# First full version of the cross-attention and FP6 feed-forward kernel in raw Bass, with hand-placed semaphores on all five engines

A Trainium2 kernel in raw Bass, reviewed for correctness before it was run.

## The reference

~~~python
import numpy as np
import jax
import jax.numpy as jnp
def _softmax(x, axis=-1):
    return jax.nn.softmax(x, axis=axis)
def _gelu(x):
    return jax.nn.gelu(x, approximate=True)
def _silu(x):
    return jax.nn.silu(x)
def _sigmoid(x):
    return jax.nn.sigmoid(x)
def _layernorm(x, axis=-1, eps=1e-05):
    m = jnp.mean(x, axis=axis, keepdims=True)
    v = jnp.var(x, axis=axis, keepdims=True)
    return (x - m) / jnp.sqrt(v + eps)
def _scatter_add(tgt, idx, src, axis=0):
    return tgt.at[idx].add(src)
def _segment_sum(src, seg, n):
    return jax.ops.segment_sum(src, seg, n)
kernel_name = 'mk_xattn_ffn_d1_seqx_r2_d97cf2'
def setup_inputs(seed: int=0):
    np.random.seed(seed)
    _w = jnp.asarray
    def _rec_inputs():
        import jax
        import jax.numpy as jnp
        _rk = jax.random.key(seed)
        x = -0.0005207 + 1.001 * jax.random.normal(jax.random.fold_in(_rk, 1), (8, 1024, 512), jnp.float32)
        _lenS = 1024 - jax.random.randint(jax.random.fold_in(_rk, 7), (8,), 0, max(1, 1024 // 4) + 1, jnp.int32)
        _lenS2 = 2048 - jax.random.randint(jax.random.fold_in(_rk, 8), (8,), 0, max(1, 2048 // 4) + 1, jnp.int32)
        _ctx_1024P = jax.random.normal(jax.random.fold_in(_rk, 11), (8, 16, 512), jnp.float32)
        _ctx_1024c = jax.random.dirichlet(jax.random.fold_in(_rk, 511), 0.3 * jnp.ones((16,), jnp.float32), (8, 2048))
        _ctx_1024t = jnp.einsum('bsk,bkd->bsd', _ctx_1024c, _ctx_1024P)
        _ctx_1024t = _ctx_1024t * jax.lax.rsqrt(jnp.mean(jnp.square(_ctx_1024t)) + 1e-12) * 0.953939
        ctx_1024 = 2.81802e-05 + 1.00001 * (_ctx_1024t + 0.3 * jax.random.normal(jax.random.fold_in(_rk, 611), (8, 2048, 512), jnp.float32))
        _validS = jnp.arange(1024)[None, :] < _lenS[:, None]
        _validS2 = jnp.arange(2048)[None, :] < _lenS2[:, None]
        _causal = jnp.tril(jnp.ones((1024, 1024), dtype=bool))
        mask_BxS2_bf1 = jnp.ones((8, 2048), dtype=bool)
        return (x, ctx_1024, mask_BxS2_bf1)
    x, ctx_1024, mask_BxS2_bf1 = _rec_inputs()
    def _L0_xattn_setup():
        import jax, jax.numpy as jnp
        import numpy as np
        EMB = 512
        HEADS = 16
        HEAD_DIM = EMB // HEADS
        EPS = 1e-05
        def _layer_norm(x, gamma, beta):
            m = jnp.mean(x, axis=-1, keepdims=True)
            v = jnp.mean(jnp.square(x - m), axis=-1, keepdims=True)
            return (x - m) / jnp.sqrt(v + EPS) * gamma + beta
        key = jax.random.key(seed)
        ks = jax.random.split(key, 8)
        B, Tx, Tc = (2, 512, 4096)
        scale = 1.0 / np.sqrt(EMB)
        return {'x': jax.random.normal(ks[0], (B, Tx, EMB), dtype=jnp.float32), 'context': jax.random.normal(ks[1], (B, Tc, EMB), dtype=jnp.float32), 'context_mask': jnp.ones((B, Tc), dtype=bool), 'Wq': jax.random.normal(ks[2], (EMB, EMB), dtype=jnp.float32) * scale, 'Wk': jax.random.normal(ks[3], (EMB, EMB), dtype=jnp.float32) * scale, 'Wv': jax.random.normal(ks[4], (EMB, EMB), dtype=jnp.float32) * scale, 'Wo': jax.random.normal(ks[5], (EMB, EMB), dtype=jnp.float32) * scale, 'bo': jnp.zeros((EMB,), dtype=jnp.float32), 'g1': jnp.ones((EMB,), dtype=jnp.float32), 'b1': jnp.zeros((EMB,), dtype=jnp.float32), 'g2': jnp.ones((EMB,), dtype=jnp.float32), 'b2': jnp.zeros((EMB,), dtype=jnp.float32)}
    _L0_xattn_all = _L0_xattn_setup()
    _L0_xattn_in = {k: v for k, v in _L0_xattn_all.items() if k in ('Wq', 'Wk', 'Wv', 'Wo', 'bo', 'g1', 'b1', 'g2', 'b2')}
    del _L0_xattn_all
    def _L0_ffn_setup():
        import jax, jax.numpy as jnp
        import numpy as np
        BLOCK_SIZE = 32
        FP6_E2M3_MAX = 7.5
        def _build_fp6_e2m3_grid():
            vals = set()
            for bits in range(64):
                s = bits >> 5 & 1
                e = bits >> 3 & 3
                m = bits & 7
                v = m / 8.0 if e == 0 else (1.0 + m / 8.0) * 2.0 ** (e - 1)
                vals.add(-v if s else v)
            return np.array(sorted(vals), dtype=np.float32)
        _GRID = jnp.asarray(_build_fp6_e2m3_grid())
        def _nearest_on_grid(x, grid):
            idx = jnp.clip(jnp.searchsorted(grid, x), 0, grid.shape[0] - 1)
            idx_lo = jnp.maximum(idx - 1, 0)
            v_hi = grid[idx]
            v_lo = grid[idx_lo]
            return jnp.where(jnp.abs(x - v_lo) <= jnp.abs(x - v_hi), v_lo, v_hi)
        def _mx_quantize(t, eps=1e-30):
            rows, K = t.shape
            blocks = t.reshape(rows, K // BLOCK_SIZE, BLOCK_SIZE)
            scales = jnp.maximum(jnp.max(jnp.abs(blocks), axis=-1) / FP6_E2M3_MAX, eps)
            q = _nearest_on_grid(blocks / scales[..., None], _GRID)
            return (q, scales)
        key = jax.random.key(seed)
        k1, k2, k3 = jax.random.split(key, 3)
        x = jax.random.normal(k1, (8, 4096, 512), dtype=jnp.float32)
        weight = jax.random.normal(k2, (512, 512), dtype=jnp.float32) * 0.02
        bias = jax.random.normal(k3, (512,), dtype=jnp.float32) * 0.02
        return {'x': x, 'weight': weight, 'bias': bias}
    _L0_ffn_all = _L0_ffn_setup()
    _L0_ffn_in = {k: v for k, v in _L0_ffn_all.items() if k in ('weight', 'bias')}
    del _L0_ffn_all
    return {'x': x, 'ctx_1024': ctx_1024, 'mask_BxS2_bf1': mask_BxS2_bf1, 'L0_xattn_Wq': _L0_xattn_in['Wq'], 'L0_xattn_Wk': _L0_xattn_in['Wk'], 'L0_xattn_Wv': _L0_xattn_in['Wv'], 'L0_xattn_Wo': _L0_xattn_in['Wo'], 'L0_xattn_bo': _L0_xattn_in['bo'], 'L0_xattn_g1': _L0_xattn_in['g1'], 'L0_xattn_b1': _L0_xattn_in['b1'], 'L0_xattn_g2': _L0_xattn_in['g2'], 'L0_xattn_b2': _L0_xattn_in['b2'], 'L0_ffn_weight': _L0_ffn_in['weight'], 'L0_ffn_bias': _L0_ffn_in['bias']}
def reference(x, ctx_1024, mask_BxS2_bf1, L0_xattn_Wq, L0_xattn_Wk, L0_xattn_Wv, L0_xattn_Wo, L0_xattn_bo, L0_xattn_g1, L0_xattn_b1, L0_xattn_g2, L0_xattn_b2, L0_ffn_weight, L0_ffn_bias):
    import jax
    import jax.numpy as jnp
    def _L0_xattn_ref(x, context, context_mask, Wq, Wk, Wv, Wo, bo, g1, b1, g2, b2):
        import jax, jax.numpy as jnp
        import numpy as np
        EMB = 512
        HEADS = 16
        HEAD_DIM = EMB // HEADS
        EPS = 1e-05
        def _layer_norm(x, gamma, beta):
            m = jnp.mean(x, axis=-1, keepdims=True)
            v = jnp.mean(jnp.square(x - m), axis=-1, keepdims=True)
            return (x - m) / jnp.sqrt(v + EPS) * gamma + beta
        B, Tx, C = x.shape
        Tc = context.shape[1]
        xn = _layer_norm(x, g1, b1)
        cn = _layer_norm(context, g2, b2)
        q = (xn @ Wq.T).reshape(B, Tx, HEADS, HEAD_DIM)
        k = (cn @ Wk.T).reshape(B, Tc, HEADS, HEAD_DIM)
        v = (cn @ Wv.T).reshape(B, Tc, HEADS, HEAD_DIM)
        scores = jnp.einsum('bqhs,bkhs->bhqk', q, k) / np.sqrt(HEAD_DIM)
        scores = jnp.where(context_mask[:, None, None, :], scores, -jnp.inf)
        attn = jax.nn.softmax(scores, axis=-1)
        out = jnp.einsum('bhqk,bkhs->bqhs', attn, v).reshape(B, Tx, C)
        return out @ Wo.T + bo
    def _L0_ffn_ref(x, weight, bias):
        import jax, jax.numpy as jnp
        import numpy as np
        BLOCK_SIZE = 32
        FP6_E2M3_MAX = 7.5
        def _build_fp6_e2m3_grid():
            vals = set()
            for bits in range(64):
                s = bits >> 5 & 1
                e = bits >> 3 & 3
                m = bits & 7
                v = m / 8.0 if e == 0 else (1.0 + m / 8.0) * 2.0 ** (e - 1)
                vals.add(-v if s else v)
            return np.array(sorted(vals), dtype=np.float32)
        _GRID = jnp.asarray(_build_fp6_e2m3_grid())
        def _nearest_on_grid(x, grid):
            idx = jnp.clip(jnp.searchsorted(grid, x), 0, grid.shape[0] - 1)
            idx_lo = jnp.maximum(idx - 1, 0)
            v_hi = grid[idx]
            v_lo = grid[idx_lo]
            return jnp.where(jnp.abs(x - v_lo) <= jnp.abs(x - v_hi), v_lo, v_hi)
        def _mx_quantize(t, eps=1e-30):
            rows, K = t.shape
            blocks = t.reshape(rows, K // BLOCK_SIZE, BLOCK_SIZE)
            scales = jnp.maximum(jnp.max(jnp.abs(blocks), axis=-1) / FP6_E2M3_MAX, eps)
            q = _nearest_on_grid(blocks / scales[..., None], _GRID)
            return (q, scales)
        batch_shape = x.shape[:-1]
        in_features = x.shape[-1]
        x2 = x.astype(jnp.float32).reshape(-1, in_features)
        w2 = weight.astype(jnp.float32)
        xq, xs = _mx_quantize(x2)
        wq, ws = _mx_quantize(w2)
        xd = (xq * xs[..., None]).reshape(x2.shape)
        wd = (wq * ws[..., None]).reshape(w2.shape)
        out = xd @ wd.T + bias
        return out.reshape(*batch_shape, -1)
    x = x + _L0_xattn_ref(_layernorm(x, axis=-1), ctx_1024, mask_BxS2_bf1, L0_xattn_Wq, L0_xattn_Wk, L0_xattn_Wv, L0_xattn_Wo, L0_xattn_bo, L0_xattn_g1, L0_xattn_b1, L0_xattn_g2, L0_xattn_b2)
    x = x + _L0_ffn_ref(_layernorm(x, axis=-1), L0_ffn_weight, L0_ffn_bias)
    return x
_drawn_inputs = setup_inputs
def setup_inputs(seed=0):
    import zlib
    import numpy as np
    out = dict(_drawn_inputs(seed))
    spreads = {'L0_xattn_bo': (0.0, 0.1),
     'L0_xattn_g1': (1.0, 0.2),
     'L0_xattn_b1': (0.0, 0.452),
     'L0_xattn_g2': (1.0, 0.2),
     'L0_xattn_b2': (0.0, 0.1)}
    factors = {'L0_ffn_bias': 3.546}
    for name, (base, spread) in spreads.items():
        noise = np.random.default_rng([zlib.crc32(name.encode()), seed]).standard_normal(out[name].shape)
        drawn = base * np.exp(spread * noise) if base else spread * noise
        out[name] = jnp.asarray(drawn.astype(out[name].dtype))
    for name, factor in factors.items():
        out[name] = (out[name] * factor).astype(out[name].dtype)
    return out
~~~

## The kernel

A first version; none has passed the check yet.

The kernel normalises and projects each batch in 512-token chunks, and keeps keys and queries as stacked fp16 high and low parts with one mask row and one maximum row. Scores come out of a single 98-row matmul already shifted by the row maximum, so the scalar engine only applies the exponential. The row maxima of later units are computed while the current unit runs. The output projection, residual, layer norm and FP6 block quantisation (through an fp8 rounding at 1/64 scale) follow tile by tile, with SBUF regions reused between phases.

~~~python
from contextlib import ExitStack, contextmanager
import concourse.bass as bass
from concourse import mybir
F32, F16, F8, U8 = mybir.dt.float32, mybir.dt.float16, mybir.dt.float8e4, mybir.dt.uint8
ALU, ACT, AX = mybir.AluOpType, mybir.ActivationFunctionType, mybir.AxisListType
P = 128
HALF = 512
EPS = 1e-5
MASK_K = MASK_Q = 60000.0
MAX_SCALE = 256.0
BLOCK = 32
FP6_MAX, SCALE_MIN = 7.5, 1e-30
FP8_STEP = 64.0
class Chain:
    def __init__(self, eng, sem):
        self.eng, self.sem, self.base, self.n = eng, sem, 0, 0
    def did(self, ins):
        ins.then_inc(self.sem, 1)
        self.n += 1
    def settle(self):
        self.eng.wait_ge(self.sem, self.base + self.n)
    @contextmanager
    def loop(self, count, per):
        with self.eng.Fori(0, count) as i:
            base, n = self.base, self.n
            self.base, self.n = base + n + i * per, 0
            yield i
            assert self.n == per, (self.n, per)
            self.base, self.n = base, n + count * per
def build(nc, x, ctx_in, mask, wqT, wkT, wvT, woT, bo, affine_in, w, wb, out):
    B, T, D = x.shape
    C = ctx_in.shape[1]
    H, HD = 16, D // 16
    CC = D // P
    G = H * HD // P
    J = P // HD
    assert (T, C, D, CC, G, J) == (1024, 2048, 512, 4, 4, 4)
    KT = C // P
    NU = 2 * G
    QT = HALF // P
    CCH, XCH = C // HALF, T // HALF
    NCH = CCH + XCH
    NB = D // BLOCK
    SCALE = float(HD) ** -0.5
    TT = T // P
    mask_dram = nc.dram_tensor("mask_rows", [B, C], F16, kind="Internal").ap()
    with ExitStack() as es:
        sb = lambda name, shape, dt: es.enter_context(nc.sbuf_tensor(name, shape, dt))
        sem = lambda name: es.enter_context(nc.semaphore(name))
        KA = sb("keys_stacked", [P, H * C], F16)
        QA = sb("queries_stacked", [P, NU * J * HALF], F16)
        V = sb("values", [P, KT * D], F32)
        WQ, WK, WV, WO, WD = (sb(f"w{n}T", [P, CC, D], F32) for n in "qkvod")
        R = sb("region", [P, 8192], F32)
        T4 = [R[:, 2048 * i:2048 * i + 2048].rearrange("p (c t) -> p c t", c=CC) for i in range(2)]
        X4 = R[:, 4096:6144].rearrange("p (n d) -> p n d", n=4)
        KS = R[:, 6144:8192].bitcast(F16).rearrange("p (s g t) -> p s g t", s=2, g=G)
        PR = [R[:, 2048 * i:2048 * i + 2048].rearrange("p (j t) -> p j t", j=J) for i in range(2)]
        AO = R[:, 4096:8192]
        AOg = AO.rearrange("p (g t) -> p g t", g=G)
        X1 = R[:, 0:4096].rearrange("p (i d) -> p i d", i=TT)
        XD = [V[:, D * i:D * i + D] for i in range(2)]
        XDT = [V[:, D * (2 + i):D * (3 + i)].rearrange("p (c t) -> p c t", c=CC) for i in range(2)]
        RL = sb("row_sums_inverse", [P, HALF], F32)
        Y8 = RL[:, 0:P].bitcast(F8)
        VR = [sb(f"v_tile{i}", [P, P], F32) for i in range(2)]
        bo_all, wb_all = V[:, 4 * D:5 * D], V[:, 5 * D:6 * D]
        ident = sb("ident", [P, P], F32)
        ones = sb("ones", [P, HD], F32)
        zeros = sb("zeros", [HD, P], F16)
        affine = sb("affine", [P, 4, CC], F32)
        stats = sb("stats", [P, 4, 6], F32)
        mv = sb("mean_var", [P, 4, 2], F32)
        ve = sb("var_eps", [P, 4], F32)
        rs = sb("rstd", [P, 4], F32)
        mhalf = sb("minus_half", [P, 4], F32)
        mpart = sb("max_parts", [P, 2, J * QT, 2], F32)
        nmax = sb("minus_max", [P, 2, J * QT], F32)
        mT = [sb(f"max_rows{i}", [J * QT, P], F16) for i in range(2)]
        amax, qscale, inv64, scale64 = (sb(n, [P, NB], F32) for n in ("amax", "qscale", "inv64", "scale64"))
        PS = es.enter_context(nc.psum_tensor("banks", [P, 8, HALF], F32))
        MXB = [PS[:, 0:2, :], PS[:, 2:4, :]]
        STB = [PS[:, 4, :], PS[:, 5, :]]
        OB, LB = PS[:, 6, :], PS[:, 7, :]
        block_of = lambda c: PS[:, c, :]
        s_w = sem("weights_loaded")
        s_id = sem("ident_steps")
        s_cst = sem("constants_set")
        s_msk = sem("mask_steps")
        s_mdr = sem("mask_rows_stored")
        s_mk = sem("mask_row_loaded")
        s_x = sem("tokens_loaded")
        s_ve = sem("variance_ready")
        s_rs = sem("rstd_ready")
        s_nx = sem("tokens_normalised")
        s_tp = sem("transposed")
        s_te = sem("transposed_copied")
        s_pj = sem("projected")
        s_k1 = sem("high_part_written")
        s_k2 = sem("low_part_written")
        s_vv = sem("values_written")
        s_kd = sem("stacked_rows_stored")
        s_mxf = sem("max_scores_made")
        s_mxd = sem("max_scores_reduced")
        s_nm = sem("maxima_ready")
        s_mt = sem("maxima_transposed")
        s_mc = sem("maxima_copied")
        s_mr = sem("maxima_row_stored")
        s_st = sem("scores_made")
        s_ex = sem("exponentials_made")
        s_pv = sem("pv_steps_done")
        s_vr = sem("v_tile_copied")
        s_on = sem("unit_normalised")
        s_xl = sem("residual_loaded")
        s_xb = sem("residual_biased")
        s_op = sem("out_projected")
        s_x1 = sem("x1_made")
        s_nz = sem("x1_normalised")
        s_fb = sem("x1_biased")
        s_xd = sem("quantised")
        s_tt = sem("quantised_transposed")
        s_tc = sem("quantised_copied")
        s_ff = sem("ffn_done")
        s_y = sem("y_made")
        s_out = sem("out_stored")
        s_dve = sem("vector_chain")
        blk = es.enter_context(nc.Block())
        @blk.sync
        def _(e):
            e.dma_start(R[0:B, 0:C // 4].bitcast(U8), mask).then_inc(s_w, 16)
            for n, (dst, src) in enumerate(((WK, wkT), (WV, wvT), (WQ, wqT), (WO, woT))):
                e.dma_start(dst[:, :, :], src.rearrange("(c p) n -> p c n", p=P)).then_inc(s_w, 16)
            e.dma_start(affine[:, :, :], affine_in).then_inc(s_w, 16)
            e.dma_start(X4, w.rearrange("(n p) c -> p n c", p=P)).then_inc(s_w, 16)
            e.wait_ge(s_msk, 2)
            e.dma_start(mask_dram, R[0:B, 1024:1024 + C // 2].bitcast(F16)).then_inc(s_mdr, 16)
            e.wait_ge(s_mdr, 16)
            e.wait_ge(s_cst, 2)
            e.wait_ge(s_tt, 4)
            with e.Fori(0, B) as b:
                xb = x[bass.ds(b, 1)].rearrange("a (c n p) d -> p (a c) n d", p=P, n=4)
                cb = ctx_in[bass.ds(b, 1)].rearrange("a (c n p) d -> p (a c) n d", p=P, n=4)
                def load(src, first=False):
                    e.dma_start(X4, src).then_inc(s_x, 16)
                def stack(c):
                    e.wait_ge(s_k2, (b * NCH + c + 1) * G)
                    parts = (0, 0, 1) if c < CCH else (0, 1, 0)
                    for i, part in enumerate(parts):
                        for j in range(J):
                            rows = slice(HD * i, HD * i + HD)
                            dst = KAv[rows, :, j, c * HALF:c * HALF + HALF] if c < CCH else QAv[rows, :, c - CCH, j, :]
                            e.dma_start(dst, KS[HD * j:HD * j + HD, part, :, :]).then_inc(s_kd, 16)
                KAv = KA[:, :].rearrange("p (g j t) -> p g j t", g=G, j=J)
                QAv = QA[:, :].rearrange("p (g q j t) -> p g q j t", g=G, q=2, j=J)
                e.dma_start(KA[3 * HD:3 * HD + 1, :].rearrange("p (h t) -> p h t", h=H),
                            mask_dram[bass.ds(b, 1), :].rearrange("b (o t) -> b o t", o=1)
                            .broadcast_to([1, H, C])).then_inc(s_mk, 16)
                load(cb[:, 0])
                for c in range(NCH):
                    if c + 1 < NCH:
                        e.wait_ge(s_tp, b * (CC * NCH) + CC * (c + 1))
                        load(cb[:, c + 1] if c + 1 < CCH else xb[:, c + 1 - CCH])
                    stack(c)
                with e.Fori(0, NU // 2) as g:
                    for q in range(2):
                        e.wait_ge(s_mc, b * NU + 2 * g + q + 1)
                        e.dma_start(QA[3 * HD + 1:3 * HD + 2, bass.ds((2 * g + q) * J * HALF, J * HALF)]
                                    .rearrange("o (r p) -> o r p", p=P), mT[q][:, :]).then_inc(s_mr, 16)
                e.wait_ge(s_pv, b * (NU * KT) + NU * KT + 2)
                for row, src in ((bo_all, bo), (wb_all, wb)):
                    e.dma_start(row, src.rearrange("(a n) -> a n", a=1).broadcast_to([P, D])).then_inc(s_xl, 16)
                for h in range(2):
                    e.dma_start(X1[:, 4 * h:4 * h + 4, :], xb[:, h]).then_inc(s_xl, 16)
                ob = out[bass.ds(b, 1)].rearrange("a (i p) d -> p (a i) d", p=P)
                for i in range(TT):
                    e.wait_ge(s_y, b * TT + i + 1)
                    e.dma_start(ob[:, i, :], X1[:, i, :]).then_inc(s_out, 16)
                e.wait_ge(s_out, b * (16 * TT) + 16 * TT)
        @blk.gpsimd
        def _(e):
            e.memset(ident[:, :], 0.0).then_inc(s_id, 1)
            e.wait_ge(s_id, 1)
            e.affine_select(out=ident[:, :], in_=ident[:, :], compare_op=ALU.not_equal, fill=1.0, base=0,
                            pattern=[[-1, P]], channel_multiplier=1).then_inc(s_id, 1)
            e.memset(ones[:, :], 1.0).then_inc(s_pv, 2)
            e.memset(zeros[:, :], 0.0).then_inc(s_ex, 2)
            e.memset(mhalf[:, :], -0.5).then_inc(s_mxd, 2)
            e.wait_ge(s_mxd, 2)
            e.memset(KA[3 * HD:3 * HD + 2, :], MAX_SCALE).then_inc(s_cst, 1)
            e.wait_ge(s_cst, 1)
            e.memset(QA[3 * HD:3 * HD + 2, :], MASK_Q).then_inc(s_cst, 1)
            e.wait_ge(s_w, 16 * 7)
            e.tensor_copy(R[0:B, 2048:2048 + C], R[0:B, 0:C // 4].bitcast(U8)).then_inc(s_msk, 1)
            e.wait_ge(s_msk, 1)
            e.tensor_scalar(R[0:B, 1024:1024 + C // 2].bitcast(F16), R[0:B, 2048:2048 + C], MASK_K, -MASK_K,
                            ALU.mult, ALU.add).then_inc(s_msk, 1)
            def rstd(count, n=4):
                e.wait_ge(s_ve, count)
                e.tensor_tensor(rs[:, 0:n], ve[:, 0:n], mhalf[:, 0:n], ALU.pow).then_inc(s_rs, 1)
            per = CCH + 2 * XCH + TT
            with e.Fori(0, B) as b:
                with e.Fori(0, CCH + 2 * XCH) as c:
                    rstd(b * per + c + 1)
                e.wait_ge(s_vv, b * KT + KT)
                with e.Fori(0, G) as g:
                    for q in range(2):
                        with e.Fori(0, KT // 2) as k:
                            for u in range(2):
                                s = b * (NU * KT) + (2 * g + q) * KT + 2 * k + u
                                e.wait_ge(s_pv, s + 1)
                                e.tensor_copy(VR[u][:, :], V[:, bass.ds((2 * k + u) * D + g * P, P)]).then_inc(s_vr, 1)
                e.wait_ge(s_xl, b * 64 + 64)
                for i in range(TT + 1):
                    if i < TT:
                        e.tensor_tensor(X1[:, i, :], X1[:, i, :], bo_all, ALU.add).then_inc(s_xb, 1)
                        rstd(b * per + CCH + 2 * XCH + i + 1, 1)
                    if i > 0:
                        e.wait_ge(s_nz, b * TT + i)
                        e.tensor_tensor(X1[:, i - 1, :], X1[:, i - 1, :], wb_all, ALU.add).then_inc(s_fb, 1)
        @blk.vector
        def _(e):
            ch = Chain(e, s_dve)
            def norm_stats(tiles, n, count):
                for i, t in enumerate(tiles):
                    ch.did(e.bn_stats(stats[:, i, :], t))
                ch.settle()
                for i in range(n):
                    ch.did(e.bn_aggr(mv[:, i, :], stats[:, i, :]))
                ch.settle()
                e.tensor_scalar(ve[:, 0:n], mv[:, 0:n, 1], EPS, None, ALU.add).then_inc(s_ve, 1)
                e.wait_ge(s_rs, count)
            def centre(dst, src, i):
                return e.tensor_scalar(dst, src, mv[:, i, 0:1], rs[:, i:i + 1], ALU.subtract, ALU.mult)
            def fp6(t):
                tb = t.rearrange("p (k e) -> p k e", e=BLOCK)
                yb = Y8.rearrange("p (k e) -> p k e", e=BLOCK)
                ch.did(e.tensor_reduce(amax[:, :], tb, AX.X, ALU.max, apply_absolute_value=True))
                ch.settle()
                ch.did(e.tensor_scalar(qscale[:, :], amax[:, :], 1.0 / FP6_MAX, SCALE_MIN, ALU.mult, ALU.max))
                ch.settle()
                ch.did(e.reciprocal(inv64[:, :], qscale[:, :]))
                ch.did(e.tensor_scalar(scale64[:, :], qscale[:, :], FP8_STEP, None, ALU.mult))
                ch.settle()
                ch.did(e.tensor_scalar(inv64[:, :], inv64[:, :], 1.0 / FP8_STEP, None, ALU.mult))
                ch.settle()
                ch.did(e.tensor_tensor(yb, tb, inv64[:, :].rearrange("p (k o) -> p k o", o=1)
                                       .broadcast_to([P, NB, BLOCK]), ALU.mult, saturate=False))
                ch.settle()
                return e.tensor_tensor(tb, yb, scale64[:, :].rearrange("p (k o) -> p k o", o=1)
                                       .broadcast_to([P, NB, BLOCK]), ALU.mult)
            e.wait_ge(s_w, 16 * 7)
            for n in range(4):
                fp6(X4[:, n, :]).then_inc(s_xd, 1)
            per_norm, per_unit, per_tile = 8, 2, 8
            per_batch = CCH * per_norm + XCH * (2 * per_norm + 4) + NU * per_unit + TT * per_tile
            calls = CCH + 2 * XCH + TT
            with ch.loop(B, per_batch) as b:
                def norm(c, twice):
                    tiles = [X4[:, i, :] for i in range(4)]
                    e.wait_ge(s_x, b * (16 * NCH) + 16 * c + 16)
                    k = c if not twice else CCH + 2 * (c - CCH)
                    norm_stats(tiles, 4, b * calls + k + 1)
                    if twice:
                        for i in range(4):
                            ch.did(centre(tiles[i], tiles[i], i))
                        ch.settle()
                        norm_stats(tiles, 4, b * calls + k + 2)
                    for i in range(4):
                        last = centre(tiles[i], tiles[i], i)
                    last.then_inc(s_nx, 1)
                def low_parts(c):
                    for i in range(G):
                        e.wait_ge(s_k1, b * (NCH * G) + G * c + i + 1)
                        e.tensor_tensor(KS[:, 1, i, :], block_of(2 + i), KS[:, 0, i, :],
                                        ALU.subtract).then_inc(s_k2, 1)
                norm(0, False)
                for c in range(NCH):
                    if c + 1 < NCH:
                        norm(c + 1, c + 1 >= CCH)
                    low_parts(c)
                NH = 2 * J * QT * NU
                def max_rows(idx, buf, rows):
                    for r in rows:
                        for h in range(2):
                            e.wait_ge(s_mxf, b * NH + idx + 1)
                            e.tensor_reduce(mpart[:, buf, bass.ds(r, 1), h],
                                            MXB[h], AX.XY, ALU.max).then_inc(s_mxd, 1)
                            idx = idx + 1
                def maxima(buf, n):
                    e.wait_ge(s_mxd, b * NH + first_idx(n) + 2)
                    ch.did(e.tensor_reduce(nmax[:, buf, :], mpart[:, buf, :, :], AX.X, ALU.max, negate=True))
                    ch.settle()
                    e.tensor_scalar(nmax[:, buf, :], nmax[:, buf, :], 1.0 / MAX_SCALE, None, ALU.mult).then_inc(s_nm, 1)
                    e.wait_ge(s_mt, b * NU + n + 1)
                    e.wait_ge(s_mr, 16 * (b * NU + n))
                    e.tensor_copy(mT[buf][:, :], PS[0:J * QT, 3, 0:P]).then_inc(s_mc, 1)
                def first_idx(n):
                    if isinstance(n, int) and n == 0:
                        return 32
                    return 40 + 32 * (n - 1) + 24
                def unit(g, q, last):
                    n = 2 * g + q
                    idx = 40 + 32 * n
                    if not (last and q == 1):
                        with e.Fori(0, J - 1) as k:
                            max_rows(idx + 8 * k, 1 - q, [k * QT + t for t in range(QT)])
                        maxima(1 - q, n + 1)
                        if not last:
                            max_rows(idx + 24, q, [(J - 1) * QT + t for t in range(QT)])
                    e.wait_ge(s_pv, b * (NU * KT) + n * KT + KT + 2)
                    ch.did(e.reciprocal(RL[:, :], LB))
                    ch.settle()
                    e.tensor_tensor(AO[:, bass.ds(n * HALF, HALF)], OB, RL[:, :], ALU.mult).then_inc(s_on, 1)
                max_rows(0, 0, range(J * QT))
                maxima(0, 0)
                max_rows(32, 1, [(J - 1) * QT + t for t in range(QT)])
                with ch.loop(G - 1, 4) as g:
                    unit(g, 0, False)
                    unit(g, 1, False)
                unit(G - 1, 0, True)
                unit(G - 1, 1, True)
                def x1_tile(i):
                    e.wait_ge(s_op, b * TT + i + 1)
                    e.wait_ge(s_xb, b * TT + i + 1)
                    e.tensor_tensor(X1[:, i, :], block_of(i % 2), X1[:, i, :], ALU.add).then_inc(s_x1, 1)
                    e.wait_ge(s_x1, b * TT + i + 1)
                    norm_stats([X1[:, i, :]], 1, b * calls + CCH + 2 * XCH + i + 1)
                    if i >= 2:
                        e.wait_ge(s_tt, 4 + b * TT + i - 1)
                    centre(XD[i % 2], X1[:, i, :], 0).then_inc(s_nz, 1)
                    e.wait_ge(s_nz, b * TT + i + 1)
                    fp6(XD[i % 2]).then_inc(s_xd, 1)
                def y_tile(i):
                    e.wait_ge(s_ff, b * TT + i + 1)
                    e.wait_ge(s_fb, b * TT + i + 1)
                    e.tensor_tensor(X1[:, i, :], block_of(4 + i % 2), X1[:, i, :], ALU.add).then_inc(s_y, 1)
                x1_tile(0)
                for i in range(1, TT):
                    x1_tile(i)
                    y_tile(i - 1)
                y_tile(TT - 1)
        @blk.scalar
        def _(e):
            for n in range(4):
                e.wait_ge(s_tt, n + 1)
                e.activation(WD[:, :, n * P:n * P + P], PS[:, n % 2, :].rearrange("p (c t) -> p c t", c=CC),
                             ACT.Copy).then_inc(s_tc, 1)
            with e.Fori(0, B) as b:
                def turned(c, buf, x_side):
                    for cc in range(CC):
                        e.wait_ge(s_tp, b * (CC * NCH) + CC * c + cc + 1)
                        e.activation(T4[buf][:, cc, :], block_of(cc % 2), ACT.Identity,
                                     bias=affine[:, 2 * x_side + 1, cc:cc + 1],
                                     scale=affine[:, 2 * x_side, cc:cc + 1]).then_inc(s_te, 1)
                def high_parts(c, base):
                    e.wait_ge(s_kd, (b * NCH + c) * (16 * 3 * J))
                    for i in range(G):
                        e.wait_ge(s_pj, b * (8 * CCH + 4 * XCH) + base + i + 1)
                        e.activation(KS[:, 0, i, :], block_of(2 + i), ACT.Copy).then_inc(s_k1, 1)
                def values(c, base):
                    for i in range(4):
                        e.wait_ge(s_pj, b * (8 * CCH + 4 * XCH) + base + 4 + i + 1)
                        e.activation(V[:, bass.ds((4 * c + i) * D, D)], block_of(2 + i), ACT.Copy).then_inc(s_vv, 1)
                turned(0, 0, 0)
                for c in range(NCH):
                    base = 8 * min(c, CCH) + 4 * max(c - CCH, 0)
                    high_parts(c, base)
                    if c + 1 < NCH:
                        turned(c + 1, (c + 1) % 2, int(c + 1 >= CCH))
                    if c < CCH:
                        values(c, base)
                with e.Fori(0, NU * KT // 4) as k:
                    for u in range(4):
                        s = b * (NU * KT) + 4 * k + u
                        e.wait_ge(s_pv, s + 1)
                        for j in range(J):
                            e.wait_ge(s_st, J * s + j + 1)
                            e.activation(PR[u % 2][:, j, :], STB[j % 2], ACT.Exp, scale=SCALE).then_inc(s_ex, 1)
                for i in range(TT):
                    e.wait_ge(s_tt, 4 + b * TT + i + 1)
                    if i >= 2:
                        e.wait_ge(s_ff, b * TT + i - 1)
                    e.activation(XDT[i % 2], block_of(2 + i % 2).rearrange("p (c t) -> p c t", c=CC),
                                 ACT.Copy).then_inc(s_tc, 1)
        @blk.tensor
        def _(e):
            def turn(dst, src):
                for i in range(4):
                    mm = e.transpose(dst[:, i * P:i * P + P], src(i), ident[:, :])
                return mm
            e.wait_ge(s_id, 2)
            for n in range(4):
                e.wait_ge(s_xd, n + 1)
                if n >= 2:
                    e.wait_ge(s_tc, n - 1)
                turn(block_of(n % 2), lambda c: X4[:, n, c * P:c * P + P]).then_inc(s_tt, 1)
            e.wait_ge(s_tc, 4)
            e.wait_ge(s_cst, 2)
            e.wait_ge(s_w, 16 * 7)
            with e.Fori(0, B) as b:
                def turn_chunk(c):
                    e.wait_ge(s_nx, b * NCH + c + 1)
                    for cc in range(CC):
                        k = CC * c + cc
                        if k >= 2:
                            e.wait_ge(s_te, b * (CC * NCH) + k - 1)
                        turn(block_of(cc % 2), lambda i: X4[:, i, cc * P:cc * P + P]).then_inc(s_tp, 1)
                def contract(bank, lhs, rhs):
                    for cc in range(CC):
                        mm = e.matmul(bank, lhs(cc), rhs(cc), start=(cc == 0), stop=(cc == CC - 1))
                    return mm
                turn_chunk(0)
                for c in range(NCH):
                    tok = T4[c % 2]
                    W = WK if c < CCH else WQ
                    e.wait_ge(s_te, b * (CC * NCH) + CC * (c + 1))
                    for i in range(G):
                        if 0 < c <= CCH:
                            e.wait_ge(s_vv, b * KT + 4 * (c - 1) + i + 1)
                        elif c > CCH:
                            e.wait_ge(s_k2, (b * NCH + c - 1) * G + i + 1)
                        contract(block_of(2 + i), lambda cc: W[:, cc, i * P:i * P + P],
                                 lambda cc: tok[:, cc, :]).then_inc(s_pj, 1)
                    if c + 1 < NCH:
                        turn_chunk(c + 1)
                    if c < CCH:
                        for i in range(4):
                            e.wait_ge(s_k2, (b * NCH + c) * G + i + 1)
                            contract(block_of(2 + i), lambda cc: tok[:, cc, i * P:i * P + P],
                                     lambda cc: WV[:, cc, :]).then_inc(s_pj, 1)
                NH = 2 * J * QT * NU
                MXR, STR = 3 * HD + 1, 3 * HD + 2
                def max_row(idx, g, q, j, t):
                    n = 2 * g + q
                    for h in range(2):
                        e.wait_ge(s_mxd, b * NH + idx + h + 1)
                        for k in range(2):
                            mm = e.matmul(MXB[h][:, k, :], QA[0:MXR, bass.ds((n * J + j) * HALF + t * P, P)],
                                          KA[0:MXR, bass.ds((g * J + j) * C + (2 * h + k) * HALF, HALF)],
                                          start=True, stop=True)
                        mm.then_inc(s_mxf, 1)
                def turn_maxima(n, buf):
                    e.wait_ge(s_nm, b * NU + n + 1)
                    e.matmul(PS[0:J * QT, 3, 0:P], nmax[:, buf, :], ident[:, :], start=True, stop=True).then_inc(s_mt, 1)
                def scores(g, q, kt):
                    n = 2 * g + q
                    s = b * (NU * KT) + n * KT + kt
                    for j in range(J):
                        e.wait_ge(s_ex, J * s + j + 1)
                        e.matmul(STB[j % 2], KA[0:STR, bass.ds((g * J + j) * C + kt * P, P)],
                                 QA[0:STR, bass.ds((n * J + j) * HALF, HALF)], start=True, stop=True).then_inc(s_st, 1)
                def weigh(g, q, kt, buf, end):
                    s = b * (NU * KT) + (2 * g + q) * KT + kt
                    e.wait_ge(s_ex, J * s + J + 2)
                    e.wait_ge(s_vr, s + 1)
                    for j in range(J):
                        e.matmul(OB[HD * j:HD * j + HD, :], VR[buf][:, HD * j:HD * j + HD], PR[buf][:, j, :],
                                 start=False, stop=end, skip_group_check=True)
                    for j in range(J):
                        mm = e.matmul(LB[HD * j:HD * j + HD, :], ones[:, :], PR[buf][:, j, :],
                                      start=False, stop=end, skip_group_check=True)
                    mm.then_inc(s_pv, 1)
                def unit(g, q, last):
                    n = 2 * g + q
                    idx = 40 + 32 * n
                    more = not (last and q == 1)
                    e.wait_ge(s_mr, 16 * (b * NU + n) + 16)
                    scores(g, q, 0)
                    e.wait_ge(s_on, b * NU + n)
                    for bank in (OB, LB):
                        e.matmul(bank[:, 0:2], zeros[:, :], zeros[:, 0:2], start=True, stop=False,
                                 skip_group_check=True)
                    ng, nq = (g, 1) if q == 0 else (g + 1, 0)
                    with e.Fori(0, J - 1) as k:
                        for u in range(4):
                            scores(g, q, 4 * k + u + 1)
                            if more:
                                max_row(idx + 8 * k + 2 * u, ng, nq, k, u)
                            weigh(g, q, 4 * k + u, u % 2, False)
                    scores(g, q, KT - 3)
                    weigh(g, q, KT - 4, 0, False)
                    if more:
                        turn_maxima(n + 1, 1 - q)
                    for u in (1, 2, 3):
                        if u < 3:
                            scores(g, q, KT - 3 + u)
                        if not last:
                            for t in ((0,), (1,), (2, 3))[u - 1]:
                                if t == 0:
                                    e.wait_ge(s_mc, b * NU + n + 2)
                                max_row(idx + 24 + 2 * t, g + 1, q, J - 1, t)
                        weigh(g, q, KT - 4 + u, u % 2, u == 3)
                e.wait_ge(s_kd, (b * NCH + NCH) * (16 * 3 * J))
                e.wait_ge(s_mk, b * 16 + 16)
                e.wait_ge(s_vv, b * KT + KT)
                for j in range(J):
                    for t in range(QT):
                        max_row(8 * j + 2 * t, 0, 0, j, t)
                turn_maxima(0, 0)
                e.wait_ge(s_mc, b * NU + 1)
                for t in range(QT):
                    max_row(32 + 2 * t, 0, 1, J - 1, t)
                with e.Fori(0, G - 1) as g:
                    unit(g, 0, False)
                    unit(g, 1, False)
                unit(G - 1, 0, True)
                unit(G - 1, 1, True)
                e.wait_ge(s_on, b * NU + NU)
                for i in range(TT + 1):
                    if i < TT:
                        if i >= 2:
                            e.wait_ge(s_x1, b * TT + i - 1)
                        contract(block_of(i % 2), lambda cc: AOg[:, cc, i * P:i * P + P],
                                 lambda cc: WO[:, cc, :]).then_inc(s_op, 1)
                    if i > 0:
                        k = i - 1
                        e.wait_ge(s_xd, 4 + b * TT + k + 1)
                        if k >= 2:
                            e.wait_ge(s_tc, 4 + b * TT + k - 1)
                        turn(block_of(2 + k % 2), lambda c: XD[k % 2][:, c * P:c * P + P]).then_inc(s_tt, 1)
                        e.wait_ge(s_tc, 4 + b * TT + k + 1)
                        if k >= 2:
                            e.wait_ge(s_y, b * TT + k - 1)
                        contract(block_of(4 + k % 2), lambda cc: XDT[k % 2][:, cc, :],
                                 lambda cc: WD[:, cc, :]).then_inc(s_ff, 1)
def kernel(x, ctx_1024, mask_BxS2_bf1, L0_xattn_Wq, L0_xattn_Wk, L0_xattn_Wv, L0_xattn_Wo, L0_xattn_bo,
           L0_xattn_g1, L0_xattn_b1, L0_xattn_g2, L0_xattn_b2, L0_ffn_weight, L0_ffn_bias):
    import numpy as np
    import concourse.bacc as bacc
    from concourse.bass_utils import run_bass_kernel_spmd
    lay = np.ascontiguousarray
    ins = {
        "x": lay(x), "context": lay(ctx_1024), "mask": lay(mask_BxS2_bf1).view(np.uint8),
        "wqT": lay(np.transpose(L0_xattn_Wq)), "wkT": lay(np.transpose(L0_xattn_Wk)),
        "wvT": lay(np.transpose(L0_xattn_Wv)), "woT": lay(np.transpose(L0_xattn_Wo)), "bo": lay(L0_xattn_bo),
        "affine": lay(np.stack([np.asarray(a).reshape(-1, P).T for a in
                                (L0_xattn_g2, L0_xattn_b2, L0_xattn_g1, L0_xattn_b1)], axis=1)),
        "w": lay(L0_ffn_weight), "wb": lay(L0_ffn_bias),
    }
    nc = bacc.Bacc("TRN2", target_bir_lowering=False, num_devices=1)
    aps = [nc.dram_tensor(f"in_{k}", a.shape, mybir.dt.from_np(a.dtype), kind="ExternalInput").ap()
           for k, a in ins.items()]
    y = nc.dram_tensor("out", ins["x"].shape, F32, kind="ExternalOutput").ap()
    build(nc, *aps, y)
    r = run_bass_kernel_spmd(nc, [{f"in_{k}": a for k, a in ins.items()}], core_ids=[0])
    return r.results[0]["out"]
~~~

## The check

The check is the build for the chip, then a run in the instruction-level simulator with its race detector on. The run must end, and the outputs must be finite and agree with the reference within bounds. The ways it can end:

A. it passes
B. a data race: two accesses to the same memory (SBUF, PSUM or DRAM) that nothing orders, a PSUM bank conflict among them
C. a semaphore race: a wait that different increments can meet, or an increment or clear that is not ordered with a wait and can change what the wait sees
D. deadlock or hang: instructions wait on each other for ever, whether the build finds the cycle, the simulator stops, or the run times out
E. NaN or inf turns up in an output or on the way
F. wrong values: finite, but they differ from the reference by more than the check allows
G. a read of memory that was never written or still holds another tile's data, or an access out of bounds
H. the build refuses the kernel: no space, an operand or instruction that the hardware rules do not allow, or a check of the builder such as low-precision accumulation
I. the chip stops the program with an error

## The review, before the run

**Space.** KA is 64 KiB, QA, V and R are 32 KiB each, and the five weights take 40 KiB. With the small tensors the total is about 205.2 KiB per partition, under the roughly 208 KiB the Trainium skill's SBUF page gives as usable. PSUM is exactly eight banks.

**Vector chain counts.** A single norm makes 4+4 = 8 increments and a double norm 8+4+8 = 20. A unit pair makes 4, and the attention phase makes 1+3·4+2+1 = 16 = `NU * per_unit`. An output tile makes 2+6 = 8. The assertion in `Chain.loop` holds.

**Chunk phase.**
- X4 is reloaded only after `s_tp` reaches 4(c+1).
- Banks 0 and 1 wait for `s_te` at k-1.
- Banks 2 to 5 wait for `s_vv` or `s_k2` of the previous occupant.
- KS is rewritten only after `e.wait_ge(s_kd, (b * NCH + c) * (16 * 3 * J))`. Twelve DMAs of 16 make 192, and none of chunk c's can be in flight yet, so the wait is unambiguous.
- T4 is overwritten only after a later transpose, which follows the old buffer's last matmul in PE order.

**Credits.** `s_pv`, `s_ex` and `s_mxd` each start with 2 from a Pool memset. No other engine can increment them first: PE waits on `s_ex` or `s_mxd` before its first product, and `s_vr` follows the Pool memsets. Waits at s+1, J·s+j+1 and idx+h+1 then give two-deep buffers for VR and PR, STB, and MXB.

**Maxima.** Indices run 0–31 for unit 0, 32–39 for unit 1's last head, then 40+32n. The final range is 232–255, so 256 = NH per batch. `first_idx` gives 32 and then 64, matching the reductions made. Bank 3 serves both MXB[1] and the transposed maxima. `s_nm` protects the write, and PE waits for `s_mc` before the next maximum row. `s_mr` never has two stores outstanding, because `maxima(n+1)` waits for store n.

**PV accumulation.** A two-column zero matmul with `start=True` covers all 128 partitions. The Trainium skill's PSUM page says that this clears the written bits over the whole bank in every quadrant touched. Columns 0–1 then add to zero and the rest overwrite. `s_on` orders it after the previous unit's reads.

**Aliases.**
- PR and X1 over T4, and AO over X4 and KS, are separated by `s_pv`, `s_kd` and the final `s_out` wait.
- XD, XDT and the two bias rows in V are written only after the last VR copy, through `s_pv` or PE order.

**Tail.** PE, DVE, ACT and Pool advance with two-deep banks. x1(2) needs transpose 0, and FFN(2) needs y(0), which follows x1(1). No cycle appears. Pool adds `wb_all` only after `s_nz`, when the centring read is over.

**Layouts.** The head index g·4+j agrees in KA, QA, VR and AO. Parts (0,0,1) against (0,1,0) give hi·hi, hi·lo and lo·hi. The affine stack order matches `2 * x_side`.

**Numerics.** 60000 is exact in fp16. The fp16 rounding of max/256 shifts a query's scores equally and cancels in the row sum. At 1/64 scale, e4m3 has step 2^-9 below 2^-5, then 2^-8, then 2^-7. Those are exactly the E2M3 steps of 1/8, 1/4 and 1/2. For the same scaled value, only exact ties differ.

**Uninitialised reads.** Rows 96 and 97 are set before use. Every mpart entry is written before its reduction. Y8 and RL are rewritten before each read.

**Least trust.** Builder rules that the code alone does not settle:
- fp32 matmuls into `OB[HD * j:HD * j + HD, :]` at partition 96 with no explicit tile position.
- The store of a [16,128] tile into a [1,16,128] row view.
- Pool `ALU.pow`, and memset increments of 2.

The skill's TensorE page lists 96 as a legal column tile, and the DMA element counts agree, so none is a clear refusal. The next risk is the written-bits idiom, if the simulator's clear region is narrower than the bank.

Chances: A 57%, B 8%, C 4%, D 5%, E 3%, F 6%, G 2%, H 14%, I 1%.

Forecast: A

## The result

The version passed the check.

## Why

No run with a part left out is shown, so the reasons below come from the code and the pass confirms only the whole. Every slip named here is not run.

**Attention pipeline.** The Pool memsets ending in `.then_inc(s_pv, 2)`, `.then_inc(s_ex, 2)` and `.then_inc(s_mxd, 2)` give two credits each. At step s the scalar engine waits for `s_pv` at s+1. Less the credits, s−1 steps are then complete, so step s−2, the last reader of `PR[u % 2]`, has finished. The same wait on Pool guards `VR[u]`. In `scores`, the wait J·s+j+1 means the exponential two score tiles back has read its bank. Without the credits on `s_ex` and `s_pv`, PE would wait for `s_ex` and the scalar engine for `s_pv`, both at zero. With three, `VR` or a score bank could be rewritten while still read.

**PV accumulation.** All products use `start=False`, because the Python body of the `Fori` cannot mark only its first trip. The two-column zero matmul covers 128 partitions with `start=True`, so each quadrant's bits in the bank are cleared. Columns 0–1 then add to zero and the others overwrite. `e.wait_ge(s_on, b * NU + n)` holds it back until the vector engine has read the previous unit. A zero matmul over only 32 partitions would leave three heads of each group with uncleared bits.

**Row maxima.** Reductions number 32 + 8 + 7·24 + 6·8 = 256 per batch, which equals `NH`. Bank 3 is shared by `MXB[1]` and the transposed maxima. `s_nm` comes after the reductions, and PE waits for `s_mc` before the next maximum row. In the first unit with `last` set no such row follows, and the following unit's `s_mr` wait covers the bank. A single row store is in flight at a time: in `unit`, `turn_maxima(n + 1, 1 - q)` follows PE's `s_mr` wait for store n, and `e.wait_ge(s_mr, 16 * (b * NU + n))` in `maxima` repeats that order on the vector engine. With two in flight, their increments could together meet a wait meant for one.

**Chunk phase.** PE runs K(c), the transposes of c+1, then V(c). The vector engine runs norm(c+1) before the low parts of c. No cycle forms, because the load of c+1 needs chunk c's transposes and, by sync's own order, the low parts of c−1, and neither needs anything of chunk c+1. The twelve stacking DMAs share `s_kd`, but the wait is for all 192 counts per earlier chunk and chunk c's own are not yet issued.

**Region reuse.** `R` first holds the mask and the feed-forward weight. Sync waits for `s_mdr` at 16 and `s_tt` at 4 before the first token load. At a batch's end `e.wait_ge(s_out, b * (16 * TT) + 16 * TT)` precedes the next loads. The mask row and tokens of the next batch, and so every later write to `R`, `V`, `KA` and `QA`, come after the old output has been stored.

**Vector chain.** Eight or twenty increments per chunk, sixteen for attention and eight per output tile agree with `per_batch`, and `assert self.n == per` checks this while building.

**Numbers.** At 1/64 scale the fp8 steps 2^-9, 2^-8 and 2^-7 are the E2M3 steps. The rounded maximum shifts all scores of one query alike and cancels in the row sum.

The evidence does not settle the margin of the numerical agreement. It also does not show how much the detector credits to engine order where only the last of several instructions carries an increment, as in `turn`, `contract` and the last loop of `norm`.

## On a chip

The simulator pass leaves open the chip's own rounding and tables: the skill's ScalarE page reports measured errors of up to 165 ULP for the exponential, and nothing shown gives the chip's result for Pool `ALU.pow` or the fp8 write. Timing under real DMA completion orders was not run on a chip either, and nothing shown covers it.

## The review in hindsight

The forecast was right. What decided it was counting credits and indices with numbers: the two-deep credits, the 256 maximum reductions against `NH`, and the argument that `s_kd` and `s_mr` cannot be met by a later transfer's increments. It also took the clearing of written bits to span the bank and all quadrants of the output, which fits the pass.

There are real gaps. The first use of `X4` and `R` for the feed-forward weight and the mask was not covered, nor was the DRAM write and read of `mask_dram`. Their orders are the lines `e.wait_ge(s_tt, 4)` and `e.wait_ge(s_mdr, 16)`. The tail was closed with "No cycle appears" on two dependencies, without listing Pool's order of `s_xb`, `s_ve` and `s_nz`. Groups where only the last instruction signals, such as the transposes in `turn`, were not named as an assumption.

The builder doubts (partition 96, the reshaped row store, Pool power) were fairly marked as open, and the build accepted them.

## What to carry to other kernels

In a kernel with hand-placed semaphores, write each wait as "which use has finished", subtract the starting credits, and compare totals per batch with the stride in the wait. For a semaphore shared by several DMAs, show that no DMA beyond those the wait counts can have added to it before the wait is met. Where accumulation starts with a separate clearing matmul, check that it covers every quadrant the products write, that no other accumulation is open in those quadrants of the bank, and that the last reader is waited for first.
